# Block-0 adjacency loading, its running-maximum levels on VectorE, and the lag of the numerator matmuls in a graph-attention kernel with layer norm

A Trainium2 kernel in raw Bass, reviewed for correctness before it was run.

## The reference

~~~python
import numpy as np
import jax
import jax.numpy as jnp
def _softmax(x, axis=-1):
    return jax.nn.softmax(x, axis=axis)
def _gelu(x):
    return jax.nn.gelu(x, approximate=True)
def _silu(x):
    return jax.nn.silu(x)
def _sigmoid(x):
    return jax.nn.sigmoid(x)
def _layernorm(x, axis=-1, eps=1e-05):
    m = jnp.mean(x, axis=axis, keepdims=True)
    v = jnp.var(x, axis=axis, keepdims=True)
    return (x - m) / jnp.sqrt(v + eps)
def _scatter_add(tgt, idx, src, axis=0):
    return tgt.at[idx].add(src)
def _segment_sum(src, seg, n):
    return jax.ops.segment_sum(src, seg, n)
kernel_name = 'mk_adj_resnorm_d1_adj_r2_ec7791'
def setup_inputs(seed: int=0):
    np.random.seed(seed)
    _w = jnp.asarray
    def _rec_inputs():
        import jax
        import jax.numpy as jnp
        _gk = jax.random.key(seed)
        x = -9.806e-05 + 1 * jax.random.normal(jax.random.fold_in(_gk, 1), (4096, 64), jnp.float32)
        _a = jax.random.bernoulli(jax.random.fold_in(_gk, 2), 0.000488281, (4096, 4096))
        adj = _a.astype(jnp.int32)
        return (x, adj)
    x, adj = _rec_inputs()
    def _L0_gnn_setup():
        import jax, jax.numpy as jnp
        import numpy as np
        ALPHA = 0.2
        NEG_BIG = -9000000000000000.0
        key = jax.random.key(seed)
        k1, k2, k3, k4, k5 = jax.random.split(key, 5)
        N, M, F_in, F_out = (4096, 4096, 64, 64)
        item_embs = jax.random.normal(k1, (N, F_in), dtype=jnp.float32)
        entity_embs = jax.random.normal(k2, (M, F_in), dtype=jnp.float32)
        adj = jax.random.randint(k3, (N, M), 0, 2, dtype=jnp.int32)
        W = jax.random.normal(k4, (F_in, F_out), dtype=jnp.float32)
        a = jax.random.normal(k5, (2 * F_out, 1), dtype=jnp.float32)
        return {'item_embs': item_embs, 'entity_embs': entity_embs, 'adj': adj, 'W': W, 'a': a}
    _L0_gnn_all = _L0_gnn_setup()
    _L0_gnn_in = {k: v for k, v in _L0_gnn_all.items() if k in ('entity_embs', 'W', 'a')}
    del _L0_gnn_all
    return {'x': x, 'adj': adj, 'L0_gnn_entity_embs': _L0_gnn_in['entity_embs'], 'L0_gnn_W': _L0_gnn_in['W'], 'L0_gnn_a': _L0_gnn_in['a']}
def reference(x, adj, L0_gnn_entity_embs, L0_gnn_W, L0_gnn_a):
    import jax
    import jax.numpy as jnp
    def _L0_gnn_ref(item_embs, entity_embs, adj, W, a):
        import jax, jax.numpy as jnp
        import numpy as np
        ALPHA = 0.2
        NEG_BIG = -9000000000000000.0
        F_out = W.shape[1]
        Wh = item_embs @ W
        We = entity_embs @ W
        a1 = a[:F_out, 0]
        a2 = a[F_out:, 0]
        scores = (Wh @ a1)[:, None] + (We @ a2)[None, :]
        e = jnp.where(scores > 0, scores, ALPHA * scores)
        e = jnp.where(adj > 0, e, NEG_BIG)
        attention = jax.nn.softmax(e, axis=1)
        entity_emb_weighted = attention @ entity_embs
        h_prime = entity_emb_weighted + item_embs
        return jax.nn.elu(h_prime)
    x = _layernorm(x + _L0_gnn_ref(x, L0_gnn_entity_embs, adj, L0_gnn_W, L0_gnn_a), axis=-1)
    return x
_drawn_inputs = setup_inputs
def setup_inputs(seed=0):
    import zlib
    import numpy as np
    out = dict(_drawn_inputs(seed))
    spreads = {}
    factors = {}
    for name, (base, spread) in spreads.items():
        noise = np.random.default_rng([zlib.crc32(name.encode()), seed]).standard_normal(out[name].shape)
        drawn = base * np.exp(spread * noise) if base else spread * noise
        out[name] = jnp.asarray(drawn.astype(out[name].dtype))
    for name, factor in factors.items():
        out[name] = (out[name] * factor).astype(out[name].dtype)
    return out
~~~

## The kernel before

This version passed the check below.

~~~python
from contextlib import ExitStack
import concourse.bass as bass
from concourse import mybir
ALU = mybir.AluOpType
ACT = mybir.ActivationFunctionType
BF16 = mybir.dt.bfloat16
F32 = mybir.dt.float32
I32 = mybir.dt.int32
U16 = mybir.dt.uint16
AX_X = mybir.AxisListType.X
RMAX = bass.bass_isa.ReduceOp.max
P = 128
ALPHA = 0.2
EPS = 1e-5
WALL = 2.0 ** 90
LEVELS = 65000.0
WIDTHS = (512, 1024, 1024, 1024, 512)
def gat_layernorm(nc: bass.Bass, adj_t, x_rows, ent_rows, w_t, a_cols, out):
    F = w_t.shape[0]
    NJ, NI = P * ent_rows.shape[1], P * x_rows.shape[1]
    WIDTH = WIDTHS
    BLOCKS, IB = len(WIDTH), max(WIDTH)
    START = [sum(WIDTH[:b]) for b in range(BLOCKS)]
    TILES = NJ // P
    PAIRS = TILES // 2
    CH = IB // P
    C_ALL = NI // P
    FE = F + 2
    BANK = 512
    BC = 4
    LAG = 3
    QUADS = TILES // 4
    RING = PAIRS + LAG + 3
    AHEAD = 2
    PEEL = LAG + 9
    PR = 4
    with ExitStack() as ctx:
        def sb(name, shape, dt):
            return ctx.enter_context(nc.sbuf_tensor(name, shape, dt))
        def sem(name):
            return ctx.enter_context(nc.semaphore(name))
        aux = ctx.enter_context(nc.psum_tensor("aux", [P, IB], F32))
        shift = ctx.enter_context(nc.psum_tensor("shift", [P, 2, IB], F32))
        numer = ctx.enter_context(nc.psum_tensor("numer", [P, IB], F32))
        adj_in = sb("adj_in", [P, 2, 2 * IB], I32)
        walls = sb("walls", [P, RING * 2 * IB], BF16)
        level = sb("level", [P, 2, IB], U16)
        top = sb("top", [P, 2, IB], U16)
        topf = sb("topf", [P, IB], F32)
        s1_row = sb("s1_row", [P, NI], F32)
        shift_all = sb("shift_all", [P, 2, IB], F32)
        shift_rows = sb("shift_rows", [2, 2, IB], BF16)
        z = sb("z", [P, 4, IB], F32)
        prob = sb("prob", [P, PR, IB], F32)
        ZR = 4
        ent = sb("ent", [P, TILES * FE], F32)
        ent3 = ent[:, :].rearrange("p (t f) -> p t f", f=FE)
        xr = sb("xr", [P, C_ALL, F], F32)
        numer_sb = topf
        ident = sb("ident", [P, P], F32)
        ones = sb("ones", [P, P], F32)
        ident_bf = sb("ident_bf", [P, P], BF16)
        minus_ident = sb("minus_ident", [P, P], BF16)
        ones_bf = sb("ones_bf", [2, P], BF16)
        wt = sb("wt", [F, F], F32)
        ac = sb("ac", [F, 2], F32)
        wa = sb("wa", [P, 2, F], F32)
        s2 = sb("s2", [P, TILES], F32)
        s2_minus = sb("s2_minus", [P, TILES], F32)
        s2_lev = sb("s2_lev", [P, TILES], F32)
        s1 = sb("s1", [P, C_ALL], F32)
        s1_08 = sb("s1_08", [P, C_ALL], F32)
        ext = sb("ext", [P, 2], F32)
        gext = sb("gext", [P, 2], F32)
        sc = sb("sc", [P, 4], F32)
        q = sb("q", [P, CH], F32)
        mu = sb("mu", [P, CH], F32)
        sm = sb("sm", [P, CH], F32)
        mx = sb("mx", [P, CH], F32)
        parts = sb("parts", [P, CH, 2], BF16)
        col_b = sb("col_b", [P, CH], F32)
        bare = sb("bare", [P, C_ALL], F32)
        ent_sum = sb("ent_sum", [P, FE], F32)
        uniform = sb("uniform", [P, CH, FE], F32)
        rden = sb("rden", [P, CH], F32)
        h = sb("h", [P, CH, F], F32)
        neg = sb("neg", [P, CH, F], F32)
        eneg = neg
        y = sb("y", [P, CH, F], F32)
        sq = neg
        mean = sb("mean", [P, CH], F32)
        var = sb("var", [P, CH], F32)
        rstd = sb("rstd", [P, CH], F32)
        wall_col = sb("wall_col", [P, 1], F32)
        half = sb("half", [P, CH], F32)
        yout = neg
        ent_in = prob[:, 0:2, :].rearrange("p t i -> p (t i)")[:, 0:TILES * F].rearrange("p (t f) -> p t f", f=F)
        ent_wa = z[:, 0:2, :].rearrange("p t i -> p (t i)")[:, 0:TILES * F].rearrange("p (t f) -> p t f", f=F)
        x_wa = prob[:, 2:4, :].rearrange("p t i -> p (t i)")[:, 0:C_ALL * F].rearrange("p (t f) -> p t f", f=F)
        adj_loaded = [sem(f"adj_loaded{i}") for i in range(2)]
        w_loaded = sem("w_loaded")
        ent_loaded = sem("ent_loaded")
        ent_made = sem("ent_made")
        x_wa_made = sem("x_wa_made")
        s1_made = sem("s1_made")
        s1_mm = sem("s1_mm")
        s1_row_made = sem("s1_row_made")
        bf_made = sem("bf_made")
        x_loaded = sem("x_loaded")
        out_stored = sem("out_stored")
        ones_made = sem("ones_made")
        ident_zero = sem("ident_zero")
        ident_made = sem("ident_made")
        pad_made = sem("pad_made")
        wall_made = sem("wall_made")
        half_made = sem("half_made")
        wa_mm = sem("wa_mm")
        wa_made = sem("wa_made")
        sum_mm = sem("sum_mm")
        setup = sem("setup")
        ext_made = sem("ext_made")
        gext_made = sem("gext_made")
        sum_made = sem("sum_made")
        walls_made = sem("walls_made")
        level_made = sem("level_made")
        top_made = sem("top_made")
        z_made = sem("z_made")
        shift_made = sem("shift_made")
        spread_mm = sem("spread_mm")
        spread_made = sem("spread_made")
        open_made = sem("open_made")
        walled_made = sem("walled_made")
        prob_made = sem("prob_made")
        prob_used = sem("prob_used")
        topf_made = sem("topf_made")
        topT_made = sem("topT_made")
        col = sem("col")
        rows_mm = sem("rows_mm")
        rows_made = sem("rows_made")
        numer_copied = sem("numer_copied")
        numerT_made = sem("numerT_made")
        uniform_made = sem("uniform_made")
        fin = sem("fin")
        eneg_made = sem("eneg_made")
        sq_made = sem("sq_made")
        rstd_made = sem("rstd_made")
        COLS = 8
        HALVED, QUARTER = BLOCKS - 2, TILES // 4
        TOTAL = TILES * BLOCKS
        NUMER_LAG = 5
        FINS = 13
        NEG_AT, Y_AT, VAR_AT = 5, 10, 12
        def slot(b, v, t=0, n=2):
            s = ((PAIRS * b + v) % RING) * (2 * IB)
            return walls[:, bass.ds(s + t * WIDTH[b], n * WIDTH[b])]
        def owned(b, t, par):
            return t == 1 and (b >= HALVED or (b >= 1 and par == 1))
        def place_of(b, t, par):
            return par if b >= HALVED else t
        def count(b, v, t, par):
            twos = (v - par) // 2
            if owned(b, t, par):
                return (b - 1) * QUARTER + twos + 1 if b < HALVED else (HALVED - 1) * QUARTER + (b - HALVED) * PAIRS + v + 1
            if b == 0:
                return 2 * v + t + 1
            if b < HALVED:
                return TILES + (b - 1) * 3 * QUARTER + 3 * twos + 2 * par + t + 1
            return TILES + (HALVED - 1) * 3 * QUARTER + (b - HALVED) * PAIRS + v + 1
        def steps(eng, do):
            for k in range(BLOCKS + 2):
                for u in range(PEEL if k else PAIRS):
                    do(k, u)
                if 1 <= k <= BLOCKS:
                    with eng.Fori(PEEL // 2, PAIRS // 2) as w:
                        do(k, w * 2)
                        do(k, w * 2 + 1, 1)
        def second(k, u, lag=LAG):
            early = isinstance(u, int) and u < lag
            b, v = (k - 2, u + PAIRS - lag) if early else (k - 1, u - lag)
            return (b, v) if 0 <= b < BLOCKS else None
        block = ctx.enter_context(nc.Block())
        @block.sync
        def _(sp):
            sp.dma_start(wt[:, :], w_t).then_inc(w_loaded, 16)
            sp.dma_start(ac[:, :], a_cols).then_inc(w_loaded, 16)
            sp.dma_start(ent_in, ent_rows).then_inc(ent_loaded, 16)
            def load(k, u, odd):
                sp.wait_ge(walls_made, PAIRS * k + u - 1)
                w = WIDTH[k]
                src = adj_t[NJ * START[k]:NJ * (START[k] + w)].rearrange("(v p m) -> v p m", p=P, m=2 * w)
                src = src[bass.ds(u, 1)].rearrange("v p m -> (v p) m")
                sp.dma_start(adj_in[:, odd, 0:2 * w], src).then_inc(adj_loaded[odd], 16)
            def load_quad(n):
                if n >= 2:
                    sp.wait_ge(walls_made, 2 * (n - 1))
                m = 4 * WIDTH[0]
                src = adj_t[P * m * n:P * m * (n + 1)].rearrange("(p m) -> p m", p=P)
                sp.dma_start(adj_in[:, n % 2, :], src).then_inc(adj_loaded[n % 2], 16)
            load_quad(0)
            load_quad(1)
            for n in range(2, QUADS):
                load_quad(n)
                if n == 3:
                    sp.dma_start(xr[:, :, :], x_rows).then_inc(x_loaded, 16)
            for k in range(1, BLOCKS + 2):
                if k < BLOCKS:
                    with sp.Fori(0, 7 * PAIRS // 16) as w:
                        load(k, w * 2, 0)
                        load(k, w * 2 + 1, 1)
                if k >= 2:
                    b = k - 2
                    sp.wait_ge(fin, FINS * (b + 1))
                    here = slice(START[b] // P, (START[b] + WIDTH[b]) // P)
                    sp.dma_start(out[:, here, :], yout[:, 0:WIDTH[b] // P, :]).then_inc(out_stored, 16)
                if k < BLOCKS:
                    with sp.Fori(7 * PAIRS // 16, PAIRS // 2) as w:
                        load(k, w * 2, 0)
                        load(k, w * 2 + 1, 1)
            sp.wait_ge(out_stored, 16 * BLOCKS)
        @block.scalar
        def _(act):
            def step(k, u, odd=None):
                odd = u % 2 if odd is None and isinstance(u, int) else (odd or 0)
                g = PAIRS * k + u
                if 1 <= k <= BLOCKS and isinstance(u, int) and u == 0:
                    w, i0 = WIDTH[k - 1], START[k - 1]
                    act.wait_ge(s1_mm, k)
                    nc.scalar.copy(s1_row[:, i0:i0 + w], aux[:, 0:w]).then_inc(s1_row_made, 1)
                if 1 <= k <= BLOCKS and isinstance(u, int) and u == (AHEAD if k == 1 else AHEAD + 2):
                    w = WIDTH[k - 1]
                    act.wait_ge(rows_mm, k)
                    nc.scalar.copy(shift_rows[:, (k - 1) % 2, 0:w], aux[0:2, 0:w]).then_inc(rows_made, 1)
                if 2 <= k <= BLOCKS and isinstance(u, int) and u == LAG + AHEAD:
                    w = WIDTH[k - 1]
                    act.wait_ge(spread_mm, k - 1)
                    nc.scalar.copy(shift_all[:, (k - 1) % 2, 0:w], aux[:, 0:w]).then_inc(spread_made, 1)
                if k >= 2 and isinstance(u, int):
                    b = k - 2
                    w, ch = WIDTH[b], WIDTH[b] // P
                    if u == LAG + AHEAD + 1:
                        act.wait_ge(prob_used, TILES * (b + 1))
                        if b >= 1:
                            act.wait_ge(numerT_made, b)
                        nc.scalar.copy(numer_sb[0:FE, 0:w], numer[0:FE, 0:w]).then_inc(numer_copied, 1)
                    if u == LAG + AHEAD + 4:
                        act.wait_ge(fin, FINS * b + NEG_AT)
                        nc.scalar.activation(eneg[:, 0:ch, :], neg[:, 0:ch, :], ACT.Exp).then_inc(eneg_made, 1)
                    if u == LAG + AHEAD + 5:
                        act.wait_ge(fin, FINS * b + Y_AT)
                        nc.scalar.activation(sq[:, 0:ch, :], y[:, 0:ch, :], ACT.Square).then_inc(sq_made, 1)
                if k < BLOCKS:
                    if k == 0:
                        act.wait_ge(adj_loaded[u // 2 % 2], 16 * (u // 4 + 1))
                        src = adj_in[:, u // 2 % 2, bass.ds(u % 2 * 2 * WIDTH[0], 2 * WIDTH[0])]
                    else:
                        act.wait_ge(adj_loaded[odd], 16 * (QUADS // 2 + PAIRS // 2 * (k - 1) + 1) + 8 * (u - odd))
                        src = adj_in[:, odd, 0:2 * WIDTH[k]]
                    nc.scalar.activation(slot(k, u), src, ACT.Relu,
                                         bias=wall_col[:, :], scale=-WALL).then_inc(walls_made, 1)
                if second(k, u, LAG + AHEAD):
                    b, v = second(k, u, LAG + AHEAD)
                    place = 2 * ((odd + LAG + AHEAD) % 2)
                    for t in range(2):
                        n = TILES * b + 2 * v + t
                        par = (odd + LAG + AHEAD) % 2
                        act.wait_ge(walled_made if owned(b, t, par) else z_made, count(b, v, t, par))
                        if b == 0 and isinstance(v, int) and v == 0:
                            act.wait_ge(ent_made, 1)
                        if b == 0 and isinstance(v, int) and v == 1:
                            act.wait_ge(s1_made, 1)
                        if not (b == 0 and isinstance(v, int) and v < PR // 2):
                            act.wait_ge(prob_used, n + 1 - PR)
                        nc.scalar.activation(prob[:, place + t, 0:WIDTH[b]], z[:, place + t, 0:WIDTH[b]], ACT.Exp,
                                             bias=s2[:, bass.ds(2 * v + t, 1)]).then_inc(prob_made, 1)
            act.wait_ge(wall_made, 1)
            steps(act, step)
        @block.gpsimd
        def _(pool):
            nc.gpsimd.memset(ident[:, :], 0.0).then_inc(ident_zero, 1)
            pool.wait_ge(ident_zero, 1)
            nc.gpsimd.affine_select(out=ident[:, :], in_=ident[:, :], compare_op=ALU.not_equal, fill=1.0, base=0,
                                    pattern=[[-1, P]], channel_multiplier=1).then_inc(ident_made, 1)
            pool.wait_ge(ident_made, 1)
            nc.gpsimd.tensor_copy(ident_bf[:, :], ident[:, :]).then_inc(bf_made, 1)
            nc.gpsimd.memset(ones_bf[:, :], 1.0).then_inc(bf_made, 1)
            nc.gpsimd.tensor_scalar(minus_ident[:, :], ident[:, :], -1.0, None, ALU.mult).then_inc(bf_made, 1)
            nc.gpsimd.memset(ent3[:, :, F:FE], 1.0).then_inc(pad_made, 1)
            nc.gpsimd.memset(half[:, :], -0.5).then_inc(half_made, 1)
            pool.wait_ge(ext_made, 2)
            nc.gpsimd.partition_all_reduce(gext[:, :], ext[:, :], P, RMAX).then_inc(gext_made, 1)
            nc.gpsimd.tensor_copy(ent3[:, :, 0:F], ent_in).then_inc(ent_made, 1)
            pool.wait_ge(x_loaded, 16)
            nc.gpsimd.tensor_tensor(x_wa, xr[:, :, :], wa[:, 0, :].unsqueeze(1).to_broadcast([P, C_ALL, F]),
                                    ALU.mult).then_inc(x_wa_made, 1)
            def step(k, u, odd=None):
                odd = u % 2 if odd is None and isinstance(u, int) else (odd or 0)
                if k >= 2 and isinstance(u, int) and u == LAG:
                    b = k - 2
                    pool.wait_ge(sum_made, 1)
                    pool.wait_ge(col, COLS * (b + 1))
                    ch, c0 = WIDTH[b] // P, START[b] // P
                    nc.gpsimd.tensor_tensor(uniform[:, 0:ch, :],
                                            bare[:, c0:c0 + ch].unsqueeze(2).to_broadcast([P, ch, FE]),
                                            ent_sum[:, :].unsqueeze(1).to_broadcast([P, ch, FE]),
                                            ALU.mult).then_inc(uniform_made, 1)
                if k >= 2 and isinstance(u, int) and u == LAG + 6:
                    b = k - 2
                    pool.wait_ge(fin, FINS * b + VAR_AT)
                    ch = WIDTH[b] // P
                    nc.gpsimd.tensor_tensor(rstd[:, 0:ch], var[:, 0:ch], half[:, 0:ch], ALU.pow).then_inc(rstd_made, 1)
                if second(k, u):
                    b, v = second(k, u)
                    par = (odd + LAG) % 2
                    if owned(b, 1, par):
                        zt = z[:, 2 * par + 1, 0:WIDTH[b]]
                        pool.wait_ge(open_made, count(b, v, 1, par))
                        nc.gpsimd.tensor_tensor(zt, zt, slot(b, v, 1, 1), ALU.subtract).then_inc(walled_made, 1)
            steps(pool, step)
        @block.vector
        def _(dve):
            n_setup = [0]
            def link(ins):
                n_setup[0] += 1
                ins.then_inc(setup, 1)
                dve.wait_ge(setup, n_setup[0])
            nc.vector.memset(wall_col[:, :], WALL).then_inc(wall_made, 1)
            nc.vector.memset(ones[:, :], 1.0).then_inc(ones_made, 1)
            dve.wait_ge(wa_mm, 1)
            nc.vector.tensor_copy(wa[:, :, :].rearrange("p s f -> p (s f)"), aux[:, 0:2 * F]).then_inc(wa_made, 1)
            dve.wait_ge(ent_loaded, 16)
            dve.wait_ge(wa_made, 1)
            link(nc.vector.tensor_tensor(ent_wa, ent_in, wa[:, 1, :].unsqueeze(1).to_broadcast([P, TILES, F]),
                                         ALU.mult))
            link(nc.vector.tensor_reduce(s2[:, :], ent_wa, AX_X, ALU.add))
            nc.vector.tensor_reduce(ext[:, 0:1], s2[:, :], AX_X, ALU.max).then_inc(ext_made, 1)
            link(nc.vector.tensor_scalar(s2_lev[:, :], s2[:, :], -1.0, None, ALU.mult))
            nc.vector.tensor_reduce(ext[:, 1:2], s2_lev[:, :], AX_X, ALU.max).then_inc(ext_made, 1)
            link(nc.vector.tensor_scalar(s2_minus[:, :], s2[:, :], -(1.0 - ALPHA), None, ALU.mult))
            dve.wait_ge(gext_made, 1)
            link(nc.vector.tensor_tensor(sc[:, 0:1], gext[:, 0:1], gext[:, 1:2], ALU.add))
            link(nc.vector.tensor_scalar(sc[:, 1:2], sc[:, 0:1], 1e-6, 1.0 / LEVELS, ALU.max, ALU.mult))
            link(nc.vector.reciprocal(sc[:, 2:3], sc[:, 1:2]))
            link(nc.vector.tensor_scalar(s2_lev[:, :], s2[:, :], gext[:, 1:2], sc[:, 2:3], ALU.add, ALU.mult))
            link(nc.vector.tensor_scalar(s2_lev[:, :], s2_lev[:, :], 1.0, None, ALU.add))
            def top_ends(b):
                dve.wait_ge(top_made, (PAIRS - 1) * (b + 1))
                if b >= 1:
                    dve.wait_ge(topT_made, b)
                w = WIDTH[b]
                nc.vector.tensor_tensor(topf[:, 0:w], top[:, 0, 0:w], top[:, 1, 0:w], ALU.max).then_inc(topf_made, 1)
            def columns(b):
                n = [COLS * b]
                def chain(ins):
                    n[0] += 1
                    ins.then_inc(col, 1)
                    dve.wait_ge(col, n[0])
                ch, c0 = WIDTH[b] // P, START[b] // P
                here = slice(c0, c0 + ch)
                dve.wait_ge(topT_made, b + 1)
                if b == 0:
                    dve.wait_ge(s1_made, 1)
                else:
                    dve.wait_ge(rows_mm, b)
                chain(nc.vector.tensor_reduce(q[:, 0:ch], aux[:, 0:WIDTH[b]].rearrange("p (c j) -> p c j", j=P), AX_X, ALU.max))
                chain(nc.vector.tensor_scalar(bare[:, here], q[:, 0:ch], 0.0, None, ALU.is_equal))
                chain(nc.vector.tensor_scalar(mu[:, 0:ch], q[:, 0:ch], sc[:, 1:2], gext[:, 1:2], ALU.mult, ALU.subtract))
                chain(nc.vector.tensor_tensor(sm[:, 0:ch], mu[:, 0:ch], s1[:, here], ALU.add))
                chain(nc.vector.scalar_tensor_tensor(out=mx[:, 0:ch], in0=sm[:, 0:ch], scalar=ALPHA, in1=sm[:, 0:ch],
                                                     op0=ALU.mult, op1=ALU.max))
                chain(nc.vector.scalar_tensor_tensor(out=col_b[:, 0:ch], in0=s1[:, here], scalar=ALPHA, in1=mx[:, 0:ch],
                                                     op0=ALU.mult, op1=ALU.subtract))
                chain(nc.vector.tensor_copy(parts[:, 0:ch, 0], col_b[:, 0:ch]))
                chain(nc.vector.tensor_tensor(parts[:, 0:ch, 1], col_b[:, 0:ch], parts[:, 0:ch, 0], ALU.subtract))
            def finish(b, part):
                n = [FINS * b + {0: 0, 1: NEG_AT, 2: Y_AT, 3: VAR_AT}[part]]
                def chain(ins, hold=True):
                    n[0] += 1
                    ins.then_inc(fin, 1)
                    if hold:
                        dve.wait_ge(fin, n[0])
                ch, c0 = WIDTH[b] // P, START[b] // P
                wide = [P, ch, F]
                xs = xr[:, c0:c0 + ch, :]
                if part == 0:
                    dve.wait_ge(numerT_made, b + 1)
                    dve.wait_ge(uniform_made, b + 1)
                    banks, per = ch // BC, BC * FE
                    tr = aux[:, 0:banks * BANK].rearrange("p (a r) -> p a r", r=BANK)[:, :, 0:per]
                    uni = uniform[:, 0:ch, :].rearrange("p (a c) f -> p a (c f)", a=banks)
                    chain(nc.vector.tensor_tensor(uni, tr, uni, ALU.add))
                    chain(nc.vector.reciprocal(rden[:, 0:ch].unsqueeze(2), uniform[:, 0:ch, F:F + 1]))
                    chain(nc.vector.tensor_tensor(h[:, 0:ch, :], uniform[:, 0:ch, 0:F], rden[:, 0:ch].unsqueeze(2).to_broadcast(wide),
                                                  ALU.mult))
                    if b == 0:
                        dve.wait_ge(x_loaded, 16)
                    chain(nc.vector.tensor_tensor(h[:, 0:ch, :], h[:, 0:ch, :], xs, ALU.add))
                    if b >= 1:
                        dve.wait_ge(out_stored, 16 * b)
                    chain(nc.vector.tensor_scalar(neg[:, 0:ch, :], h[:, 0:ch, :], 0.0, None, ALU.min), hold=False)
                if part == 1:
                    dve.wait_ge(eneg_made, b + 1)
                    chain(nc.vector.scalar_tensor_tensor(out=h[:, 0:ch, :], in0=h[:, 0:ch, :], scalar=0.0, in1=eneg[:, 0:ch, :],
                                                         op0=ALU.max, op1=ALU.add))
                    chain(nc.vector.scalar_tensor_tensor(out=h[:, 0:ch, :], in0=h[:, 0:ch, :], scalar=-1.0, in1=xs,
                                                         op0=ALU.add, op1=ALU.add))
                    chain(nc.vector.tensor_reduce(mean[:, 0:ch], h[:, 0:ch, :], AX_X, ALU.add))
                    chain(nc.vector.tensor_scalar(mean[:, 0:ch], mean[:, 0:ch], 1.0 / F, None, ALU.mult))
                    chain(nc.vector.tensor_tensor(y[:, 0:ch, :], h[:, 0:ch, :], mean[:, 0:ch].unsqueeze(2).to_broadcast(wide),
                                                  ALU.subtract), hold=False)
                if part == 2:
                    dve.wait_ge(sq_made, b + 1)
                    chain(nc.vector.tensor_reduce(var[:, 0:ch], sq[:, 0:ch, :], AX_X, ALU.add))
                    chain(nc.vector.tensor_scalar(var[:, 0:ch], var[:, 0:ch], 1.0 / F, EPS, ALU.mult, ALU.add), hold=False)
                if part == 3:
                    dve.wait_ge(rstd_made, b + 1)
                    chain(nc.vector.tensor_tensor(yout[:, 0:ch, :], y[:, 0:ch, :],
                                                  rstd[:, 0:ch].unsqueeze(2).to_broadcast(wide), ALU.mult), hold=False)
            def step(k, u, odd=None):
                g = PAIRS * k + u
                fixed = isinstance(u, int)
                odd = u % 2 if odd is None and fixed else (odd or 0)
                if 1 <= k <= BLOCKS and fixed and u == 0:
                    top_ends(k - 1)
                if k < BLOCKS:
                    dve.wait_ge(walls_made, g + 1)
                    first = fixed and u == 0
                    dst = top if first else level
                    if first and k >= 1:
                        dve.wait_ge(topf_made, k)
                    if not first and not (k == 0 and fixed and u == 1):
                        dve.wait_ge(top_made, (PAIRS - 1) * k + u - 1)
                    for t in range(2):
                        nc.vector.tensor_scalar(dst[:, t, 0:WIDTH[k]], slot(k, u, t, 1), 0.0, s2_lev[:, bass.ds(2 * u + t, 1)],
                                                ALU.is_equal, ALU.mult).then_inc(level_made, 1)
                sec = second(k, u)
                for t in range(2):
                    if sec:
                        b, v = sec
                        n = TILES * b + 2 * v + t
                        par = (odd + LAG) % 2
                        if not (b == 0 and fixed and v < 2):
                            dve.wait_ge(prob_made, n + 1 - ZR)
                        zt = z[:, 2 * par + t, 0:WIDTH[b]]
                        s1s = s1_row[:, START[b]:START[b] + WIDTH[b]]
                        minus = s2_minus[:, bass.ds(2 * v + t, 1)]
                        if owned(b, t, par):
                            if fixed and v == (0 if b >= HALVED else 1):
                                dve.wait_ge(spread_made, b)
                            nc.vector.scalar_tensor_tensor(out=zt, in0=s1s, scalar=minus,
                                                           in1=shift_all[:, b % 2, 0:WIDTH[b]],
                                                           op0=ALU.max, op1=ALU.add).then_inc(open_made, 1)
                        else:
                            dve.wait_ge(shift_made, count(b, v, t, par))
                            nc.vector.scalar_tensor_tensor(out=zt, in0=s1s, scalar=minus,
                                                           in1=shift[:, place_of(b, t, par), 0:WIDTH[b]],
                                                           op0=ALU.max, op1=ALU.add).then_inc(z_made, 1)
                    if t == 0 and k < BLOCKS and not first:
                        dve.wait_ge(level_made, 2 * (g + 1))
                        now = top[:, :, 0:WIDTH[k]]
                        nc.vector.tensor_tensor(now, now, level[:, :, 0:WIDTH[k]],
                                                ALU.max).then_inc(top_made, 1)
                if 1 <= k <= BLOCKS and fixed and u == 0:
                    columns(k - 1)
                if k >= 2 and fixed and LAG + 3 <= u <= LAG + 6:
                    finish(k - 2, u - LAG - 3)
                if k == 0 and fixed and u == PEEL - 1:
                    dve.wait_ge(x_wa_made, 1)
                    nc.vector.tensor_reduce(s1[:, :], x_wa, AX_X, ALU.add).then_inc(s1_made, 1)
                    dve.wait_ge(s1_made, 1)
                    nc.vector.tensor_scalar(s1_08[:, :], s1[:, :], 1.0 - ALPHA, None, ALU.mult).then_inc(s1_made, 1)
                    dve.wait_ge(sum_mm, 1)
                    nc.vector.tensor_copy(ent_sum[:, :], numer[:, 0:FE]).then_inc(sum_made, 1)
            steps(dve, step)
        @block.tensor
        def _(pe):
            pe.wait_ge(w_loaded, 32)
            for n in range(2):
                mm = nc.tensor.matmul(aux[:, n * F:(n + 1) * F], ac[:, n:n + 1].to_broadcast([F, P]), wt[:, :],
                                      start=True, stop=True)
            mm.then_inc(wa_mm, 1)
            pe.wait_ge(ent_made, 1)
            pe.wait_ge(pad_made, 1)
            pe.wait_ge(ones_made, 1)
            for t in range(TILES):
                mm = nc.tensor.matmul(numer[:, 0:FE], ones[:, :], ent3[:, t, :],
                                      start=(t == 0), stop=(t == TILES - 1))
            mm.then_inc(sum_mm, 1)
            pe.wait_ge(ident_made, 1)
            pe.wait_ge(bf_made, 3)
            lies = {}
            def shift_less_wall(n):
                b, t = n // TILES, n % 2
                par = n % 4 // 2
                if n % TILES == 0:
                    pe.wait_ge(rows_made, b + 1)
                if owned(b, t, par):
                    return
                place = place_of(b, t, par)
                if place in lies:
                    pe.wait_ge(z_made, lies[place])
                lies[place] = count(b, n % TILES // 2, t, par)
                wall = slot(b, n % TILES // 2, t, 1)
                for i in range(0, WIDTH[b], BANK):
                    nc.tensor.matmul(shift[:, place, i:i + BANK], minus_ident[:, :], wall[:, i:i + BANK],
                                     start=True, stop=False)
                for i in range(0, WIDTH[b], BANK):
                    mm = nc.tensor.matmul(shift[:, place, i:i + BANK], ones_bf[:, :], shift_rows[:, b % 2, i:i + BANK],
                                          start=False, stop=True)
                mm.then_inc(shift_made, 1)
            def sums(n):
                b, j = n // TILES, n % TILES
                pe.wait_ge(prob_made, n + 1)
                if n == 0:
                    pe.wait_ge(sum_made, 1)
                if j == 0 and b >= 1:
                    pe.wait_ge(numer_copied, b)
                for i in range(0, WIDTH[b], BANK):
                    mm = nc.tensor.matmul(numer[0:FE, i:i + BANK], ent3[:, j, :], prob[:, n % PR, i:i + BANK],
                                          start=j == 0, stop=j == TILES - 1)
                mm.then_inc(prob_used, 1)
            def step(k, u):
                fixed = True
                if 1 <= k <= BLOCKS and fixed and u == 0:
                    b = k - 1
                    pe.wait_ge(topf_made, b + 1)
                    pe.wait_ge(s1_row_made, b + 1)
                    for c in range(WIDTH[b] // P):
                        mm = nc.tensor.transpose(aux[:, c * P:(c + 1) * P], topf[:, c * P:(c + 1) * P], ident[:, :])
                    mm.then_inc(topT_made, 1)
                if k < BLOCKS and u == PEEL - 1:
                    if k == 0:
                        pe.wait_ge(s1_made, 2)
                    if k >= 1:
                        pe.wait_ge(rows_made, k)
                    if k >= 2:
                        pe.wait_ge(fin, FINS * (k - 2) + 1)
                    for i in range(WIDTH[k] // P):
                        c = START[k] // P + i
                        mm = nc.tensor.matmul(aux[:, i * P:(i + 1) * P], s1_08[:, c:c + 1].to_broadcast([P, P]),
                                              ident[:, :], start=True, stop=True)
                    mm.then_inc(s1_mm, 1)
                if k >= 2 and fixed and u == LAG + 3:
                    b = k - 2
                    pe.wait_ge(numer_copied, b + 1)
                    if k <= BLOCKS:
                        pe.wait_ge(spread_made, k - 1)
                    if b >= 1:
                        pe.wait_ge(fin, FINS * (b - 1) + 1)
                    for c in range(WIDTH[b] // P):
                        at = c // BC * BANK + c % BC * FE
                        mm = nc.tensor.transpose(aux[:, at:at + FE], numer_sb[0:FE, c * P:(c + 1) * P],
                                                 ident[0:FE, 0:FE])
                    mm.then_inc(numerT_made, 1)
                for t in range(2):
                    n = TILES * (k - 1) + 2 * (u - LAG) + t
                    if 0 <= n < TOTAL:
                        shift_less_wall(n)
                        if n % TILES == 0 and n >= TILES:
                            b = n // TILES
                            for i in range(0, WIDTH[b], BANK):
                                mm = nc.tensor.matmul(aux[:, i:i + BANK], ones_bf[:, :],
                                                      shift_rows[:, b % 2, i:i + BANK], start=True, stop=True)
                            mm.then_inc(spread_mm, 1)
                    if 0 <= n - NUMER_LAG < TOTAL:
                        sums(n - NUMER_LAG)
                    if 1 <= k <= BLOCKS and u == 1 and t == 0:
                        b = k - 1
                        pe.wait_ge(col, COLS * (b + 1))
                        for i in range(WIDTH[b] // P):
                            mm = nc.tensor.matmul(aux[0:2, i * P:(i + 1) * P], parts[:, i, :], ident_bf[:, :],
                                                  start=True, stop=True)
                        mm.then_inc(rows_mm, 1)
            for k in range(BLOCKS + 2):
                for u in range(PAIRS if k <= BLOCKS else PEEL):
                    step(k, u)
def kernel(x, adj, L0_gnn_entity_embs, L0_gnn_W, L0_gnn_a):
    import numpy as np
    import concourse.bacc as bacc
    from concourse.bass_utils import run_bass_kernel_spmd
    x, adj, ent, w, a = (np.asarray(v) for v in (x, adj, L0_gnn_entity_embs, L0_gnn_W, L0_gnn_a))
    n_i, n_j = adj.shape
    f = w.shape[1]
    pairs = n_j // 256
    cut = [sum(WIDTHS[:b]) for b in range(len(WIDTHS) + 1)]
    assert cut[-1] == n_i
    arrays = {
        "adj_t": np.concatenate([adj[lo:hi].reshape(hi - lo, n_j // (128 * n), n, 128).transpose(1, 3, 2, 0).reshape(-1)
                                 for lo, hi, n in zip(cut, cut[1:], [4] + [2] * len(cut))]),
        "x_rows": x.reshape(n_i // 128, 128, f).transpose(1, 0, 2),
        "ent_rows": ent.reshape(n_j // 128, 128, f).transpose(1, 0, 2),
        "w_t": w.T,
        "a_cols": a.reshape(2, f).T,
    }
    arrays = {k: np.ascontiguousarray(v) for k, v in arrays.items()}
    nc = bacc.Bacc("TRN2", target_bir_lowering=False, num_devices=1)
    args = {k: nc.dram_tensor(k, v.shape, mybir.dt.from_np(v.dtype), kind="ExternalInput").ap()
            for k, v in arrays.items()}
    out = nc.dram_tensor("out", (128, n_i // 128, f), F32, kind="ExternalOutput").ap()
    gat_layernorm(nc, out=out, **args)
    r = run_bass_kernel_spmd(nc, [arrays], core_ids=[0])
    return r.results[0]["out"].transpose(1, 0, 2).reshape(n_i, f)
~~~

## The change

The first 512-wide block now loads its adjacency as sixteen pair-sized DMAs into four quarter slots of `adj_in`, each slot with its own semaphore, so ScalarE can start on the first pair sooner. VectorE folds that block four tiles at a time into the full width of `top` and `level`, which halves the number of max instructions, and merges the two halves in `top_ends(0)`. The numerator matmuls follow the shift matmuls by four tiles instead of five. The host layout becomes the same pair layout for every block.

~~~diff
--- before.py
+++ after.py
@@ -97,8 +97,9 @@
         ent_in = prob[:, 0:2, :].rearrange("p t i -> p (t i)")[:, 0:TILES * F].rearrange("p (t f) -> p t f", f=F)
         ent_wa = z[:, 0:2, :].rearrange("p t i -> p (t i)")[:, 0:TILES * F].rearrange("p (t f) -> p t f", f=F)
         x_wa = prob[:, 2:4, :].rearrange("p t i -> p (t i)")[:, 0:C_ALL * F].rearrange("p (t f) -> p t f", f=F)
         adj_loaded = [sem(f"adj_loaded{i}") for i in range(2)]
+        early_loaded = [sem(f"early_loaded{i}") for i in range(4)]
         w_loaded = sem("w_loaded")
         ent_loaded = sem("ent_loaded")
         ent_made = sem("ent_made")
         x_wa_made = sem("x_wa_made")
@@ -146,11 +147,13 @@
         rstd_made = sem("rstd_made")
         COLS = 8
         HALVED, QUARTER = BLOCKS - 2, TILES // 4
         TOTAL = TILES * BLOCKS
-        NUMER_LAG = 5
+        NUMER_LAG = 4
         FINS = 13
         NEG_AT, Y_AT, VAR_AT = 5, 10, 12
+        def early_in(u):
+            return adj_in[:, u // 2 % 2, u % 2 * IB:u % 2 * IB + 2 * WIDTH[0]]
         def slot(b, v, t=0, n=2):
             s = ((PAIRS * b + v) % RING) * (2 * IB)
             return walls[:, bass.ds(s + t * WIDTH[b], n * WIDTH[b])]
         def owned(b, t, par):
@@ -189,19 +192,17 @@
                 w = WIDTH[k]
                 src = adj_t[NJ * START[k]:NJ * (START[k] + w)].rearrange("(v p m) -> v p m", p=P, m=2 * w)
                 src = src[bass.ds(u, 1)].rearrange("v p m -> (v p) m")
                 sp.dma_start(adj_in[:, odd, 0:2 * w], src).then_inc(adj_loaded[odd], 16)
-            def load_quad(n):
-                if n >= 2:
-                    sp.wait_ge(walls_made, 2 * (n - 1))
-                m = 4 * WIDTH[0]
-                src = adj_t[P * m * n:P * m * (n + 1)].rearrange("(p m) -> p m", p=P)
-                sp.dma_start(adj_in[:, n % 2, :], src).then_inc(adj_loaded[n % 2], 16)
-            load_quad(0)
-            load_quad(1)
-            for n in range(2, QUADS):
-                load_quad(n)
-                if n == 3:
+            def load_early(u):
+                if u >= 4:
+                    sp.wait_ge(walls_made, u - 3)
+                m = 2 * WIDTH[0]
+                src = adj_t[P * m * u:P * m * (u + 1)].rearrange("(p m) -> p m", p=P)
+                sp.dma_start(early_in(u), src).then_inc(early_loaded[u % 4], 16)
+            for u in range(PAIRS):
+                load_early(u)
+                if u == 7:
                     sp.dma_start(xr[:, :, :], x_rows).then_inc(x_loaded, 16)
             for k in range(1, BLOCKS + 2):
                 if k < BLOCKS:
                     with sp.Fori(0, 7 * PAIRS // 16) as w:
@@ -249,12 +250,12 @@
                         act.wait_ge(fin, FINS * b + Y_AT)
                         nc.scalar.activation(sq[:, 0:ch, :], y[:, 0:ch, :], ACT.Square).then_inc(sq_made, 1)
                 if k < BLOCKS:
                     if k == 0:
-                        act.wait_ge(adj_loaded[u // 2 % 2], 16 * (u // 4 + 1))
-                        src = adj_in[:, u // 2 % 2, bass.ds(u % 2 * 2 * WIDTH[0], 2 * WIDTH[0])]
+                        act.wait_ge(early_loaded[u % 4], 16 * (u // 4 + 1))
+                        src = early_in(u)
                     else:
-                        act.wait_ge(adj_loaded[odd], 16 * (QUADS // 2 + PAIRS // 2 * (k - 1) + 1) + 8 * (u - odd))
+                        act.wait_ge(adj_loaded[odd], 16 * (PAIRS // 2 * (k - 1) + 1) + 8 * (u - odd))
                         src = adj_in[:, odd, 0:2 * WIDTH[k]]
                     nc.scalar.activation(slot(k, u), src, ACT.Relu,
                                          bias=wall_col[:, :], scale=-WALL).then_inc(walls_made, 1)
                 if second(k, u, LAG + AHEAD):
@@ -341,13 +342,32 @@
             link(nc.vector.tensor_scalar(sc[:, 1:2], sc[:, 0:1], 1e-6, 1.0 / LEVELS, ALU.max, ALU.mult))
             link(nc.vector.reciprocal(sc[:, 2:3], sc[:, 1:2]))
             link(nc.vector.tensor_scalar(s2_lev[:, :], s2[:, :], gext[:, 1:2], sc[:, 2:3], ALU.add, ALU.mult))
             link(nc.vector.tensor_scalar(s2_lev[:, :], s2_lev[:, :], 1.0, None, ALU.add))
+            def tops(k):
+                return QUADS - 1 + (PAIRS - 1) * (k - 1) + (1 if k >= 2 else 0)
+            def top_of_four(n):
+                dve.wait_ge(walls_made, 2 * (n + 1))
+                if n >= 2:
+                    dve.wait_ge(top_made, n - 1)
+                dst = (level if n else top)[:, :, :].rearrange("p a i -> p (a i)")
+                w = WIDTH[0]
+                for t in range(4):
+                    nc.vector.tensor_scalar(dst[:, t * w:(t + 1) * w], slot(0, 2 * n + t // 2, t % 2, 1), 0.0,
+                                            s2_lev[:, 4 * n + t:4 * n + t + 1], ALU.is_equal,
+                                            ALU.mult).then_inc(level_made, 1)
+                if n:
+                    dve.wait_ge(level_made, 4 * (n + 1))
+                    nc.vector.tensor_tensor(top[:, :, :], top[:, :, :], level[:, :, :], ALU.max).then_inc(top_made, 1)
             def top_ends(b):
-                dve.wait_ge(top_made, (PAIRS - 1) * (b + 1))
+                dve.wait_ge(top_made, tops(b + 1))
                 if b >= 1:
                     dve.wait_ge(topT_made, b)
                 w = WIDTH[b]
+                if b == 0:
+                    halves = top[:, :, 0:w]
+                    nc.vector.tensor_tensor(halves, halves, top[:, :, w:2 * w], ALU.max).then_inc(top_made, 1)
+                    dve.wait_ge(top_made, QUADS)
                 nc.vector.tensor_tensor(topf[:, 0:w], top[:, 0, 0:w], top[:, 1, 0:w], ALU.max).then_inc(topf_made, 1)
             def columns(b):
                 n = [COLS * b]
                 def chain(ins):
@@ -420,16 +440,18 @@
                 fixed = isinstance(u, int)
                 odd = u % 2 if odd is None and fixed else (odd or 0)
                 if 1 <= k <= BLOCKS and fixed and u == 0:
                     top_ends(k - 1)
-                if k < BLOCKS:
+                if k == 0 and u % 2 == 0:
+                    top_of_four(u // 2)
+                if 1 <= k < BLOCKS:
                     dve.wait_ge(walls_made, g + 1)
                     first = fixed and u == 0
                     dst = top if first else level
-                    if first and k >= 1:
+                    if first:
                         dve.wait_ge(topf_made, k)
-                    if not first and not (k == 0 and fixed and u == 1):
-                        dve.wait_ge(top_made, (PAIRS - 1) * k + u - 1)
+                    if not first:
+                        dve.wait_ge(top_made, tops(k) + 1 * (k == 1) + u - 1)
                     for t in range(2):
                         nc.vector.tensor_scalar(dst[:, t, 0:WIDTH[k]], slot(k, u, t, 1), 0.0, s2_lev[:, bass.ds(2 * u + t, 1)],
                                                 ALU.is_equal, ALU.mult).then_inc(level_made, 1)
                 sec = second(k, u)
@@ -453,9 +475,9 @@
                             dve.wait_ge(shift_made, count(b, v, t, par))
                             nc.vector.scalar_tensor_tensor(out=zt, in0=s1s, scalar=minus,
                                                            in1=shift[:, place_of(b, t, par), 0:WIDTH[b]],
                                                            op0=ALU.max, op1=ALU.add).then_inc(z_made, 1)
-                    if t == 0 and k < BLOCKS and not first:
+                    if t == 0 and 1 <= k < BLOCKS and not first:
                         dve.wait_ge(level_made, 2 * (g + 1))
                         now = top[:, :, 0:WIDTH[k]]
                         nc.vector.tensor_tensor(now, now, level[:, :, 0:WIDTH[k]],
                                                 ALU.max).then_inc(top_made, 1)
@@ -579,14 +601,13 @@
     from concourse.bass_utils import run_bass_kernel_spmd
     x, adj, ent, w, a = (np.asarray(v) for v in (x, adj, L0_gnn_entity_embs, L0_gnn_W, L0_gnn_a))
     n_i, n_j = adj.shape
     f = w.shape[1]
-    pairs = n_j // 256
     cut = [sum(WIDTHS[:b]) for b in range(len(WIDTHS) + 1)]
     assert cut[-1] == n_i
     arrays = {
-        "adj_t": np.concatenate([adj[lo:hi].reshape(hi - lo, n_j // (128 * n), n, 128).transpose(1, 3, 2, 0).reshape(-1)
-                                 for lo, hi, n in zip(cut, cut[1:], [4] + [2] * len(cut))]),
+        "adj_t": np.concatenate([adj[lo:hi].reshape(hi - lo, n_j // 256, 2, 128).transpose(1, 3, 2, 0).reshape(-1)
+                                 for lo, hi in zip(cut, cut[1:])]),
         "x_rows": x.reshape(n_i // 128, 128, f).transpose(1, 0, 2),
         "ent_rows": ent.reshape(n_j // 128, 128, f).transpose(1, 0, 2),
         "w_t": w.T,
         "a_cols": a.reshape(2, f).T,
~~~

## The check

The check is the build for the chip, then a run in the instruction-level simulator with its race detector on. The run must end, and the outputs must be finite and agree with the reference within bounds. The ways it can end:

A. it passes
B. a data race: two accesses to the same memory (SBUF, PSUM or DRAM) that nothing orders, a PSUM bank conflict among them
C. a semaphore race: a wait that different increments can meet, or an increment or clear that is not ordered with a wait and can change what the wait sees
D. deadlock or hang: instructions wait on each other for ever, whether the build finds the cycle, the simulator stops, or the run times out
E. NaN or inf turns up in an output or on the way
F. wrong values: finite, but they differ from the reference by more than the check allows
G. a read of memory that was never written or still holds another tile's data, or an access out of bounds
H. the build refuses the kernel: no space, an operand or instruction that the hardware rules do not allow, or a check of the builder such as low-precision accumulation
I. the chip stops the program with an error

## The review, before the run

**Early loads.** `early_in(u)` cycles through four disjoint 1024-word regions: (0, low), (0, high), (1, low), (1, high).
- Load `u` reuses the region of `u-4`. Its wait `walls_made >= u - 3` is met exactly when wall `u-4` has been read.
- ScalarE waits for `early_loaded[u % 4] >= 16*(u//4+1)`. Load `u` is issued only after wall `u-4`, so each semaphore has one DMA in flight.

**Hand-over to block 1.**
- `load(1,0,0)` overwrites all of `adj_in[:,0]`, last read by walls 12 and 13 (count 14). It waits for 15.
- `load(1,1,1)` overwrites `adj_in[:,1]`, last read by walls 14 and 15. It waits for 16.
- `adj_loaded` now starts at zero for block 1. The new wait is 16 at k=1, u=0 and 16*9 at k=2, u=0, which matches eight loads per parity per block.

**Layout.** The host array is (v, p, t, i) for each block. Block 0 takes 16 x 128 x 1024 words, which is 4096 x 512. The slice `P*m*u` with m=1024 matches this.

**top_of_four.**
- It runs at even u of k=0, where `steps` is fully unrolled, so n = 0..7 are Python integers.
- It waits for `walls_made >= 2*(n+1)`, which covers both pairs. ScalarE in block 0 does not wait for VectorE after `wall_made`, so looking one pair ahead closes no cycle.
- `s2_lev` column 4n+t agrees with slot pair 2n+t//2, tile t%2.
- `level` is rewritten after `top_made >= n-1`, when the previous max is done. The max waits for `level_made >= 4*(n+1)`.

**Counts.**
- `level_made` ends block 0 at 32, the same as before, so `2*(g+1)` still fits: k=1, u=1 needs 36 and gets 32+2+2.
- `top_made` is 7 after block 0 and 8 after the halves merge.
- `tops(1)=7`. At k=1 the wait is 7+u: u=1 needs 8, u=2 needs 9.
- Block 1 ends at 23 = `tops(2)`, block 2 at 38 = `tops(3)`.
- `first` is read only behind `1 <= k < BLOCKS`, so it is always defined there.

**Halves merge.** The output equals in0 exactly, and in1 is the disjoint upper half. `top_made >= QUADS` orders `topf` behind it. The block-1 overwrite of `top` waits for `topf_made`. Levels stay at or below about 65001, which uint16 holds and fp32 compares exactly.

**Walls ring.** Slot g=22 overwrites pair 0. ScalarE has by then waited for `z_made` of pair 0, which follows VectorE's level reads and PE's shift matmul.

**NUMER_LAG = 4, the place that deserves the least trust.** PE now does `sums(n-4)` after `shift_less_wall(n)`.
- Steady state: prob n-4 needs shift n-4 and `prob_used >= n-7`, which is sums(n-8). Both come earlier on PE.
- Before `rows_mm` at (k,1), PE now does sums(-8), counted from the block start. That needs ScalarE's step (k,1). ScalarE waits for `rows_mm` at u=4 when k >= 2. At k=1 it waits at u=2, but there no sums exist yet.
- `rows_made` (ScalarE u=4) unblocks PE at u=3. The sums before it reach tile -5, made at ScalarE u=2.
- The numerator copy at ScalarE u=6 needs tile -1, summed at PE u=4, t=1 from a prob of ScalarE u=4. PE's tile 0 sum, at u=5, then waits for `numer_copied`.
- The transposes at PE u=6 follow, and the last sum (n=163) is at k=6, u=4. No cycle appears.
- `prob` reuse still waits for `prob_used`. `numer` reuse still waits for `numer_copied`. No other buffer used the old lag as its ordering.

**Resources.** There are four more semaphores, 52 in all, against the 256 that the Trainium skill's overview page gives per core, of which some are reserved. SBUF and PSUM are unchanged; PSUM uses 2+4+2 banks.

Chances: A 92%, B 2%, C 1%, D 2%, E 0.5%, F 1%, G 0.5%, H 0.5%, I 0.5%.

Forecast: A

## The result

The version passed the check.

## Which parts matter

Each of these was run through the same check:

- the change without its part at lines 350 to 424 (from `nc.vector.tensor_tensor(topf[:, 0:w], top[:, 0, 0:w], top[:, 1, 0:w], `) of the kernel before: was refused by the build ("ValueError: I-1566: sem-ge-imm wait on semaphore #131 (top_made) compares with -8, which the hardware reads as unsigned 4294967288. A wait value must be between 0 and 2147483647. /   line 615, in kernel: r = run_bass_kernel_spmd(nc, [arrays], core_ids=[0])")

## Why

**Early loads.** Four semaphores guard four disjoint regions of `adj_in`. Load `u` reuses the region of load `u-4` and waits with `sp.wait_ge(walls_made, u - 3)`, so wall `u-4` has finished reading. ScalarE waits with `act.wait_ge(early_loaded[u % 4], 16 * (u // 4 + 1))`, and each semaphore has one DMA in flight. Had the four regions shared the two `adj_loaded` semaphores, two loads could be in flight on one of them. The Trainium skill's DMA page says that such a wait can be met by the other load's increments (not run here).

**Hand-over to block 1.** `load(1, 0, 0)` waits for 15 walls. Walls 12 and 13 were the last to read `adj_in[:, 0]`. Since `adj_loaded` no longer counts block 0, its wait lost the `QUADS // 2` term and starts at 16. With the term kept, ScalarE would wait for 80 at k=1, u=0. SP would have given `adj_loaded[0]` only 16, because `load(1, 2, 0)`, next in SP's order after `load(1, 1, 1)`, needs 17 walls. The seventeenth is the wall that ScalarE is holding back, so this would be a deadlock (not run).

**Counts of `top_made`.** Block 0 gives 7 maxima (n=1 to 7) and `top_ends(0)` adds the merge, making 8. At k=1 the wait `tops(k) + 1 * (k == 1) + u - 1` is 8 at u=1 and 9 at u=2. Without the `1 * (k == 1)` term, the wait at u=2 would be 8, which the merge already meets. No wait would then order the rewriting of `level` after the maximum of u=1, which reads it (not run). Block 1 ends at 23, which is `tops(2)`.

**The merge.** Tiles t=1 and t=3 of each quad lie in the upper halves of `top`, and `topf` reads only the lower ones, so the merge is needed for right values. `dve.wait_ge(top_made, QUADS)` orders `topf` after it. The skill's VectorE page says that one VectorE instruction does not safely read what the previous one wrote without a semaphore. Block 1's first write to `top` waits for `topf_made`.

**The run with a part left out.** It lacked the merge and the new dispatch at k=0, so block 0 went through the per-pair path. There k=0, u=1 evaluates `tops(0)` as 7 - 15 = -8, and `u - 1` adds 0. This is the -8 on `top_made` that the build refused. The run shows that the new count formula and the k=0 branch must go together. It says nothing about races or values, since nothing was executed.

**NUMER_LAG = 4.** In PE's order `shift_less_wall(n)` comes before `sums(n - NUMER_LAG)`. For k of 2 to 5, the last tile of the old block is summed at PE u=4 from a prob of ScalarE u=4. ScalarE copies `numer` at u=6. PE's first sum of the new block comes at u=5, t=0, after shifts 0 to 4 of that block, and waits for `numer_copied`. ScalarE can therefore finish its u=5 probs and reach the copy.

A lag of 0 would break this at k=2. PE's `sums(32)` precedes `shift_less_wall(33)` and waits for the copy. ScalarE's exp of tile 33, at u=5, precedes that copy and needs the z made from shift 33, so the engines would wait on each other for ever (not run).

**Not settled.** No run isolates the early loads, the lag or the host layout. That each is right rests on the whole version passing and on the traces above.

## On a chip

No run shown was on a chip, so the pass leaves open how sixteen smaller loads, the folded maxima and the shorter lag behave in time there, and whether they gain anything. That rests on the code alone; no timing is shown.

## The review in hindsight

The forecast was right. The deciding steps were the two recounts. "`top_made` is 7 after block 0 and 8 after the halves merge" was carried on to 23 and 38, and the lag was traced against `rows_mm`, `rows_made` and `numer_copied` with step numbers for both PE and ScalarE.

Naming `NUMER_LAG = 4` as the least trusted place was reasonable, because its safety depends on program order across several engines and not on a local wait alone. The review also noted that `first` is read only behind `1 <= k < BLOCKS`. The run with a part left out shows that the branch matters for more than `first`: without it, `tops(0)` is -8 and the build refuses the wait. No step in the review turned out wrong in a way that matters.

## What to carry to other kernels

When one block of a loop switches to a different number of semaphore increments per trip, rewrite every later wait on that semaphore as a running total, and evaluate the formula at the first trip, the hand-over trip and one later block. Check also that the formula is never reached with an index it was not written for; the left-out run was refused over a wait value of -8 for that reason. When a buffer is cut into more regions, give each in-flight load its own semaphore.
